# A change to a kernel

A Trainium2 kernel in raw Bass. Each change is traced through the code before it is run; then its result is given, and at the end why.

## The inputs

From the reference program:

~~~python
kernel_name = 'mk_adaln_attn_ffn_d1_seqx_r8_1b65b6'
~~~

The reference program's inputs, by name, type and shape:

~~~text
x: float32 [4, 256, 128]
cond_1024: float32 [4, 128]
L0_cond_w_q: float32 [128, 128]
L0_cond_b_q: float32 [128]
L0_cond_w_k: float32 [128, 128]
L0_cond_b_k: float32 [128]
L0_cond_w_v: float32 [128, 128]
L0_cond_b_v: float32 [128]
L0_cond_w_o: float32 [128, 128]
L0_cond_b_o: float32 [128]
L0_cond_w_f1: float32 [128, 512]
L0_cond_b_f1: float32 [512]
L0_cond_w_f2: float32 [512, 128]
L0_cond_b_f2: float32 [128]
L0_cond_w_ada: float32 [128, 768]
L0_cond_b_ada: float32 [768]
L0_attn_W_dq: float32 [128, 32]
L0_attn_W_uq: float32 [32, 128]
L0_attn_W_dkv: float32 [128, 32]
L0_attn_W_uk: float32 [32, 128]
L0_attn_W_uv: float32 [32, 128]
L0_attn_W_o: float32 [128, 128]
L0_cond2_Wx: float32 [128, 512]
L0_cond2_Wh: float32 [128, 512]
L0_cond2_b: float32 [512]
L0_ffn_w1: float32 [128, 512]
L0_ffn_b1: float32 [512]
L0_ffn_w2: float32 [512, 128]
L0_ffn_b2: float32 [128]
~~~

## The kernel

This version passes the check below. Parts that the changes do not touch are left out, as marked.

~~~python
import math
from contextlib import ExitStack
import concourse.bass as bass
from concourse import mybir
ALU = mybir.AluOpType
ACT = mybir.ActivationFunctionType
AX = mybir.AxisListType
F32 = mybir.dt.float32
F16 = mybir.dt.float16
BF16 = mybir.dt.bfloat16
B, S, D, H = 4, 256, 128, 16
HD = D // H
FF = 512
P = 128
HALVES = S // P
TILES = B * HALVES
GROUP = 4
NG = H // GROUP
FC = FF // P
VP = 32
LN_EXP = "natural_log_exp_and_others"
TANH_EXP = "exp_and_others"
EPS = 1e-7
MAX_TANH_ARG = 1.0 - 1e-5
CLIP = math.atanh(0.9999899864196777)
LN_EPS = 1e-6
TINY = EPS * EPS
SERIES_TO = 0.25
def _beta(a, b):
    return math.exp(math.lgamma(a) + math.lgamma(b) - math.lgamma(a + b))
HEADS_UP = _beta(HD / 2, 0.5) / _beta(D / 2, 0.5)
SCALE = 1.0 / math.sqrt(HD)
MASKED = -1e30
STEPS = 32
CHUNKS = S // STEPS
GW = 4 * B
H_SCALE = 4096.0
W_SCALE = 16.0
A_SCALE = H_SCALE * W_SCALE
def adaln_attention_lstm_ffn(nc, x, cond, w_q, b_q, w_k, b_k, w_v, b_v, w_o, b_o, w_f1, b_f1, w_f2, b_f2,
                             w_ada, b_ada, W_dq, W_uq, W_dkv, W_uk, W_uv, W_o, Wx, Wh, b_g, w1, b1, w2, b2, out):
    with ExitStack() as ctx:
        def sb(name, shape, dt=F32):
            return ctx.enter_context(nc.sbuf_tensor(name, shape, dt))
        def ps(name, shape, dt=F32):
            return ctx.enter_context(nc.psum_tensor(name, shape, dt))
        def sem(name):
            return ctx.enter_context(nc.semaphore(name))
        ident = sb("ident", [P, P])
        identb = sb("identb", [P, P], BF16)
        mask0 = sb("mask0", [P, GROUP, P], BF16)
        mask1 = sb("mask1", [P, 2, S], BF16)
        ones = sb("ones", [1, P])
        cond4 = sb("cond4", [B, D])
        condT = sb("condT", [P, B])
        condB = sb("condB", [P, B, P])
        ada_w = sb("ada_w", [P, 6 * D])
        ada_b = sb("ada_b", [1, 6 * D])
        ada = sb("ada", [P, B, 6, D])
        wqkv = sb("wqkv", [P, 3, D])
# ... lines 61 to 73 left out
        bg = sb("bg", [1, 4, D])
        wha = sb("wha", [P, 4, D], F16)
        whb = sb("whb", [P, 4, D], F16)
        w1s = sb("w1s", [P, FF])
        b1s = sb("b1s", [P, FC])
# ... lines 79 to 84 left out
        v_tm = sb("v_tm", [P, TILES, D])
        x1_tm = sb("x1_tm", [P, TILES, D])
        o_tm = sb("o_tm", [P, TILES, D])
        vT = sb("vT", [P, TILES, P])
        q_tm = sb("q_tm", [P, 3, TILES, H, HD])
        q_sq = sb("q_sq", [P, 3, TILES, H, HD])
        qT = sb("qT", [P, TILES, P])
        kT = sb("kT", [P, TILES, P])
        qz = sb("qz", [P, H, B * S])
        vaug = sb("vaug", [P, TILES, H, VP])
        hn = sb("hn", [P, 3, TILES, H])
        pT = sb("pT", [P, 2, GROUP * S])
        p_mla = pT[:].rearrange("p a (c n) -> p (a c) n", n=512)
        oTs = sb("oTs", [P, 2, S])
        rd = sb("rd", [P, 2, HALVES, GROUP])
        rdm = sb("rdm", [P, 2, GROUP])
        sm = sb("sm", [P, 24, TILES])
        nq = sb("nq", [P, 3, 3 * TILES])
        hn_x = tb[:].rearrange("p t n -> p (t n)")[:, 0:3 * TILES * H]
        hn_t = tb[:].rearrange("p t n -> p (t n)")[:, 512:512 + 3 * TILES * H]
        cT = q_sq[:].rearrange("p a t h d -> p (a t h d)")[0:64, 0:B * S]
        mx = sb("mx", [P, 2, GROUP])
        pt_mla = q_sq[:].rearrange("p a t h d -> p (a t h d)")[:, 1024:2048].rearrange("p (a n) -> p a n", a=2)
        gates = sb("gates", [P, 2, 5 * B])
        so = sb("so", [P, 2, B])
        pr = sb("pr", [P, 2, 2 * B])
        th = sb("th", [P, 2, B])
        ha = sb("ha", [P, 2, B], F16)
        hb = sb("hb", [P, 2, B], F16)
        h0 = sb("h0", [P, B])
        hist = v_tm[:].rearrange("p t n -> p (t n)").rearrange("p (t b) -> p t b", b=B)
# ... lines 116 to 119 left out
        bank = ps("bank", [P, 8, 512])
# ... lines 121 to 126 left out
        ld_xtb = sem("ld_xtb")
        consts = sem("consts")
        zeros = sem("zeros")
        dve = sem("dve_chain")
        act_ch = sem("act_chain")
# ... lines 132 to 137 left out
        roots_out = sem("roots_out")
        ratio_ready = sem("ratio_ready")
        ln_ready = sem("ln_ready")
        v_ready = sem("v_ready")
        v_turned = sem("v_turned")
        vT_ready = sem("vT_ready")
        qkv_mm = sem("qkv_mm")
        qkv_ready = sem("qkv_ready")
        qk_scaled = sem("qk_scaled")
        q_turned = sem("q_turned")
        qT_ready = sem("qT_ready")
        k_turned = sem("k_turned")
        kT_ready = sem("kT_ready")
        qz_group = [sem(f"qz_group{g}") for g in range(NG)]
        vaug_ready = sem("vaug_ready")
        score_mm = sem("score_mm")
        exp_done = sem("exp_done")
        pv_mm = sem("pv_mm")
        o_copied = sem("o_copied")
# ... lines 157 to 199 left out
        th_act = sem("th_act")
        p_ready = sem("p_ready")
        so_ready = sem("so_ready")
        ff_mm = sem("ff_mm")
        gel_ready = sem("gel_ready")
        y_mm = sem("y_mm")
        y_ready = sem("y_ready")
        stored = [sem("stored_even"), sem("stored_odd")]
        block = ctx.enter_context(nc.Block())
        x_tiles = x.rearrange("b (h p) d -> p (b h) d", p=P)
        x_steps = x.rearrange("b (c t) d -> b t c d", t=STEPS)
        out_steps = out.rearrange("b (c t) d -> c t b d", t=STEPS)
        def row(a):
            return a.rearrange("(a n) -> a n", a=1)
        def spread(a):
            return row(a).partition_broadcast(P).rearrange("p a n -> p (a n)") if len(row(a).partition_broadcast(P).shape) == 3 else row(a).partition_broadcast(P)
        def column(a, c):
            return a.rearrange("(c p) -> p c", c=c)
        def flat(a):
            return a.rearrange("p t n -> p (t n)")
        UNITS = [(0, g, b, 0) for g in range(NG) for b in range(B)]
        UNITS += [(1, g, b, i) for g in range(NG) for b in range(B) for i in range(2)]
        GROUPS = [(half, g, b) for half in range(HALVES) for g in range(NG) for b in range(B)]
        FIRST_UNITS = B * NG
        SECOND_UNITS = 2 * B * NG
        TAIL_FROM = 3 * SECOND_UNITS + 6
        FFN_FROM = S // 2
        FFN_EVERY = 16
        def group_of(m):
            return m if m < FIRST_UNITS else FIRST_UNITS + (m - FIRST_UNITS) // 2
        def last_unit(g):
            return g if g < FIRST_UNITS else FIRST_UNITS + 2 * (g - FIRST_UNITS) + 1
        def blocks(m):
            half, g, b, i = UNITS[m]
            if half == 0:
                return [(GROUP * g + j, j, 0) for j in range(GROUP)]
            return [(GROUP * g + 2 * i + j, 2 * i + j, kc) for j in range(2) for kc in range(2)]
        def f1_slot(f, k):
            base = (q_tm if f < 3 else q_sq)
            v = base[:].rearrange("p a t h d -> p (a t h d)")
            o = (f % 3) * B * S + 512 * k + (FF if f == 3 else 0)
            return v[:, o:o + 512]
        @block.sync
        def _(sp):
            sp.dma_start(cond4[:], cond).then_inc(ld_ada, 16)
            sp.dma_start(ada_w[:], w_ada).then_inc(ld_ada, 16)
            sp.dma_start(ada_b[:], row(b_ada)).then_inc(ld_ada, 16)
            sp.dma_start(wqkv[:, 0, :], w_q).then_inc(ld_qkv, 16)
            sp.dma_start(wqkv[:, 1, :], w_k).then_inc(ld_qkv, 16)
            sp.dma_start(wqkv[:, 2, :], w_v).then_inc(ld_qkv, 16)
            sp.dma_start(bqkv[:, 0, :], spread(b_q)).then_inc(ld_qkv, 16)
            sp.dma_start(bqkv[:, 1, :], spread(b_k)).then_inc(ld_qkv, 16)
            sp.dma_start(bqkv[:, 2, :], spread(b_v)).then_inc(ld_qkv, 16)
            sp.dma_start(wo_c[:], w_o).then_inc(ld_cff, 16)
            sp.dma_start(bo_c[:], spread(b_o)).then_inc(ld_cff, 16)
            sp.dma_start(wf1[:], w_f1).then_inc(ld_cff, 16)
            sp.dma_start(bf1_row[:], row(b_f1)).then_inc(ld_cff, 16)
            sp.dma_start(bf1_col[:], column(b_f1, FC), allow_slow_non_contiguous=True).then_inc(ld_cff, 16)
            sp.dma_start(wf2[:], w_f2.rearrange("(c p) d -> p c d", p=P)).then_inc(ld_cff, 16)
            sp.dma_start(bf2[:], spread(b_f2)).then_inc(ld_cff, 16)
            sp.dma_start(wd[:, 0, :], W_dq).then_inc(ld_mla, 16)
            sp.dma_start(wd[:, 1, :], W_dkv).then_inc(ld_mla, 16)
            sp.dma_start(wu[0:32, 0, :], W_uq).then_inc(ld_mla, 16)
            sp.dma_start(wu[32:64, 0, :], W_uk).then_inc(ld_mla, 16)
            sp.dma_start(wu[32:64, 1, :], W_uv).then_inc(ld_mla, 16)
            sp.dma_start(wo_m[:], W_o).then_inc(ld_mla, 16)
            for w_s, w_d in ((wx, Wx), (wh, Wh)):
                src = w_d.rearrange("k (g n) -> k g n", g=4)
                sp.dma_start(w_s[:, 0, :], src[:, 2, :]).then_inc(ld_rnn, 16)
                sp.dma_start(w_s[:, 1:3, :], src[:, 0:2, :]).then_inc(ld_rnn, 16)
                sp.dma_start(w_s[:, 3, :], src[:, 3, :]).then_inc(ld_rnn, 16)
            bsrc = row(b_g).rearrange("a (g n) -> a g n", g=4)
            sp.dma_start(bg[:, 0, :], bsrc[:, 2, :]).then_inc(ld_rnn, 16)
            sp.dma_start(bg[:, 1:3, :], bsrc[:, 0:2, :]).then_inc(ld_rnn, 16)
            sp.dma_start(bg[:, 3, :], bsrc[:, 3, :]).then_inc(ld_rnn, 16)
            sp.dma_start(w1s[:], w1).then_inc(ld_rnn, 16)
            sp.dma_start(b1s[:], column(b1, FC), allow_slow_non_contiguous=True).then_inc(ld_rnn, 16)
            sp.dma_start(w2s[:], w2.rearrange("(c p) d -> p c d", p=P)).then_inc(ld_rnn, 16)
            sp.dma_start(b2s[:], row(b2)).then_inc(ld_rnn, 16)
            for bb in range(B):
                sp.dma_start(x_tb[bb:P:B, :, :], x_steps[bb]).then_inc(ld_xtb, 16)
            sp.wait_ge(zeros, 2)
            sp.wait_ge(qT_ready, 2)
            for h in range(H):
                sp.dma_start(qz[h * HD:(h + 1) * HD, h, :], flat(qT[h * HD:(h + 1) * HD])).then_inc(qz_group[h // GROUP], 16)
            sp.wait_ge(mq_ready, 2)
            sp.wait_ge(score_mm, 2 * B * NG)
            for h in range(H):
                sp.dma_start(qz[h * HD:(h + 1) * HD, h, :], flat(qT[h * HD:(h + 1) * HD])).then_inc(qz_group[h // GROUP], 16)
            for c in range(CHUNKS):
                sp.wait_ge(y_ready, c + 1)
                sp.dma_start(out_steps[c], o_sb[:, c % 2, :]).then_inc(stored[c % 2], 16)
            for k in range(2):
                sp.wait_ge(stored[k], 8 * CHUNKS)
        @block.gpsimd
        def _(pool):
            nc.gpsimd.memset(ident[:], 0.0).then_inc(consts, 1)
            nc.gpsimd.memset(mask0[:], 0.0).then_inc(consts, 1)
            nc.gpsimd.memset(mask1[:], 0.0).then_inc(consts, 1)
            nc.gpsimd.memset(ones[:], 1.0).then_inc(consts, 1)
            pool.wait_ge(consts, 4)
            nc.gpsimd.affine_select(out=ident[:], in_=ident[:], compare_op=ALU.not_equal, fill=1.0, base=0,
                                    pattern=[[-1, P]], channel_multiplier=1).then_inc(consts, 1)
            nc.gpsimd.affine_select(out=mask0[:], in_=mask0[:], compare_op=ALU.is_ge, fill=MASKED, base=0,
                                    pattern=[[0, GROUP], [-1, P]], channel_multiplier=1).then_inc(consts, 1)
            nc.gpsimd.affine_select(out=mask1[:], in_=mask1[:], compare_op=ALU.is_ge, fill=MASKED, base=P,
                                    pattern=[[0, 2], [-1, S]], channel_multiplier=1).then_inc(consts, 1)
            pool.wait_ge(consts, 7)
            nc.gpsimd.tensor_copy(identb[:], ident[:]).then_inc(consts, 1)
            nc.gpsimd.memset(vaug[:], 0.0).then_inc(zeros, 1)
            nc.gpsimd.memset(qz[:], 0.0).then_inc(zeros, 1)
        @block.scalar
        def _(act):
            act.dma_start(x_tm[:], x_tiles).then_inc(ld_x, 16)
            taken = [0, 0]
            def col(k):
                return sm[:, k, :]
            def root(a, y):
                taken[0] += 1
                act.wait_ge(roots_in, taken[0])
                nc.scalar.activation(y, a, ACT.Ln).then_inc(act_ch, 1)
                taken[1] += 1
                act.wait_ge(act_ch, taken[1])
                nc.scalar.activation(y, y, ACT.Exp, scale=-0.5).then_inc(roots_out, 1)
            def front_roots(k):
                root(col(4), col(21))
                act.wait_ge(ratio_ready, k)
                nc.scalar.activation(col(7), col(6), ACT.Ln).then_inc(ln_ready, 1)
                root(col(4), col(21))
            def join_roots(k):
                root(col(23), col(11))
                root(col(23), col(15))
                nc.scalar.preload_act_table_set(TANH_EXP)
                act.wait_ge(tanh_in, k)
                nc.scalar.activation(col(14), col(12), ACT.Tanh).then_inc(tanh_out, 1)
            nc.scalar.preload_act_table_set(LN_EXP)
            front_roots(1)
            for bb in range(B):
                act.wait_ge(ada_mm, bb + 1)
                nc.scalar.activation(ada[:, bb].rearrange("p s d -> p (s d)"),
                                     bank[:, 2 * bb:2 * bb + 2, :].rearrange("p k n -> p (k n)")[:, 0:6 * D], ACT.Copy).then_inc(ada_ready, 1)
            root(col(23), col(10))
            for k in range(2):
                act.wait_ge(v_turned, k + 1)
                nc.scalar.activation(vT[:, 4 * k:4 * k + 4, :].rearrange("p t n -> p (t n)"), bank[:, k, :], ACT.Copy).then_inc(vT_ready, 1)
            act.wait_ge(qkv_ready, TILES)
            nc.scalar.activation(q_sq[:].rearrange("p a t h d -> p (a t h d)"),
                                 q_tm[:].rearrange("p a t h d -> p (a t h d)"), ACT.Square).then_inc(squares, 1)
            root(nq[:, 1, :], nq[:, 0, :])
            root(hn_x, hn[:].rearrange("p a t h -> p (a t h)"))
            for k in range(2):
                act.wait_ge(q_turned, k + 1)
                nc.scalar.activation(qT[:, 4 * k:4 * k + 4, :].rearrange("p t n -> p (t n)"), bank[:, k, :], ACT.Copy).then_inc(qT_ready, 1)
            act.wait_ge(ld_rnn, 16 * 13)
            for w in (wx, bg):
                for g0, g1, f in ((0, 3, .5), (3, 4, 1.)):
                    nc.scalar.mul(w[:, g0:g1, :], w[:, g0:g1, :], A_SCALE * f).then_inc(w_ready, 1)
            for g0, g1, f in ((0, 3, .5), (3, 4, 1.)):
                nc.scalar.mul(wh[:, g0:g1, :], wh[:, g0:g1, :], W_SCALE * f).then_inc(w_ready, 1)
            act.wait_ge(w_ready, 6)
            nc.scalar.activation(wha[:].rearrange("p g n -> p (g n)"), wh[:].rearrange("p g n -> p (g n)"), ACT.Copy).then_inc(w_ready, 1)
            nc.scalar.mul(h0[:], condT[:], H_SCALE).then_inc(w_ready, 1)
            for w in range(2 * B * NG):
                act.wait_ge(score_mm, w + 1)
                if w >= 2:
                    act.wait_ge(pv_mm, w - 1)
                pair = w % 2
                nc.scalar.activation(pT[:, pair, :], bank[:, 2 * pair:2 * pair + 2, :].rearrange("p k n -> p (k n)"),
                                     ACT.Exp, scale=SCALE).then_inc(exp_done, 1)
            for k in range(2):
                act.wait_ge(oT_mm, k + 1)
                nc.scalar.activation(vT[:, 4 * k:4 * k + 4, :].rearrange("p t n -> p (t n)"), bank[:, k, :], ACT.Copy).then_inc(oT_ready, 1)
            join_roots(1)
            nc.scalar.preload_act_table_set(LN_EXP)
            front_roots(2)
            root(col(23), col(10))
            for k in range(2):
                act.wait_ge(v_turned, 3 + k)
                nc.scalar.activation(vT[:, 4 * k:4 * k + 4, :].rearrange("p t n -> p (t n)"), bank[:, k, :], ACT.Copy).then_inc(vT_ready, 1)
            for t in range(TILES):
                act.wait_ge(f1n_mm, t + 1)
                nc.scalar.activation(q_sq[:].rearrange("p a t h d -> p (a t h d)")[:, 0:FF], bank[:, 4 + t % 2, :], ACT.Square,
                                     accum_out=sm[:, 20, t:t + 1]).then_inc(f1_norm, 1)
                act.wait_ge(f1_norm, t + 1)
            root(col(23), col(20))
            join_roots(2)
            for k in range(2):
                act.wait_ge(co_turned, k + 1)
                nc.scalar.activation(vT[:, 4 * k:4 * k + 4, :].rearrange("p t n -> p (t n)"), bank[:, k, :], ACT.Copy).then_inc(co_ready, 1)
            for k in range(2):
                act.wait_ge(c_mm, k + 1)
                nc.scalar.activation(cT[:, 512 * k:512 * k + 512], bank[0:64, 2 + k, :], ACT.Copy).then_inc(c_ready, 1)
            for k in range(2):
                act.wait_ge(u_mm, k + 1)
                nc.scalar.mul(flat(qT[:, 4 * k:4 * k + 4, :]), bank[:, k, :], SCALE).then_inc(mq_ready, 1)
            def m_exp(m):
                act.wait_ge(mx_ready, m + 1)
                if m >= 2:
                    act.wait_ge(mt_mm, m - 1)
                n = P * (UNITS[m][0] + 1)
                for j in range(512 // n):
                    ins = nc.scalar.activation(p_mla[:, m % 2, j * n:(j + 1) * n], bank[:, m % 2, j * n:(j + 1) * n],
                                               ACT.Exp, bias=mx[:, m % 2, j:j + 1])
                ins.then_inc(mp_ready, 1)
            for m in range(FIRST_UNITS):
                m_exp(m)
            def gelu(c):
                act.wait_ge(ff_mm, c + 1)
                if c >= 2:
                    act.wait_ge(y_mm, c - 1)
                for f in range(FC):
                    ins = nc.scalar.activation(gel[:, c % 2, f, :], bank[:, c % 2, f * P:(f + 1) * P], ACT.Gelu,
                                               scale=1.0 / H_SCALE, bias=b1s[:, f:f + 1])
                ins.then_inc(gel_ready, 1)
            def act_jobs(t):
                m, w = divmod(t, 3)
                if w == 0 and 1 <= m <= SECOND_UNITS:
                    yield lambda: m_exp(FIRST_UNITS + m - 1)
                if t >= FFN_FROM and (t - FFN_FROM) % FFN_EVERY == 3 and (t - FFN_FROM) // FFN_EVERY < CHUNKS - 1:
                    yield lambda: gelu((t - FFN_FROM) // FFN_EVERY)
            for t in range(S):
                k = t % 2
                src = bank[:, 6 + (t // STEPS) % 2, (t % STEPS) * GW:(t % STEPS + 1) * GW]
                if t == 0:
                    act.wait_ge(c_new, 1)
                act.wait_ge(gates_mm, t + 1)
                nc.scalar.activation(gates[:, k, 0:GW], src, ACT.Tanh, scale=1.0 / A_SCALE).then_inc(gates_act, 1)
                act.wait_ge(c_new, t + 2)
                nc.scalar.activation(th[:, k, :], gates[:, 1 - k, 4 * B:5 * B], ACT.Tanh, scale=0.5).then_inc(th_act, 1)
                for job in act_jobs(t):
                    job()
            gelu(CHUNKS - 1)
        @block.vector
        def _(vec):
            counts = {}
            def step(ins, signal=None):
                s = dve if signal is None else signal
                ins.then_inc(s, 1)
                counts[id(s)] = counts.get(id(s), 0) + 1
                vec.wait_ge(s, counts[id(s)])
            V = nc.vector
            def wide(a):
                return a.unsqueeze(2).to_broadcast([P, TILES, D])
# ... lines 443 to 448 left out
            def col(k):
                return sm[:, k, :]
            def rsqrt(a, y, t):
                vec.wait_ge(roots_out, counts[id(roots_in)])
                step(V.tensor_tensor(t, y, y, ALU.mult))
                step(V.scalar_tensor_tensor(t, t, -0.5, a, ALU.mult, ALU.mult))
                step(V.scalar_tensor_tensor(y, t, 1.5, y, ALU.add, ALU.mult))
            def front(src, part):
# ... lines 457 to 496 left out
                step(V.tensor_scalar(col(10), col(10), CLIP, 1.0, ALU.mult, ALU.min))
            def join(src, part, dst, signal):
                step(V.tensor_tensor(tb[:], ta[:], ta[:], ALU.mult))
                step(V.tensor_reduce(col(11), tb[:], AX.X, ALU.add))
# ... lines 501 to 535 left out
            for t in range(TILES):
                vec.wait_ge(qkv_mm, t + 1)
                V.scalar_tensor_tensor(q_tm[:, :, t].rearrange("p a h d -> p a (h d)"),
                                       bank[:, 2 + t % 4, 0:3 * D].rearrange("p (a n) -> p a n", a=3), sm[:, 10, t:t + 1],
                                       bqkv[:], ALU.mult, ALU.add).then_inc(qkv_ready, 1)
            vec.wait_ge(squares, 1)
            hn_f = hn[:].rearrange("p a t h -> p (a t) h")
            hn_g = hn[:].rearrange("p a t h -> p (a t h)")
            q_f = q_tm[:].rearrange("p a t h d -> p (a t h) d")
            step(V.tensor_reduce(hn_g, q_sq[:].rearrange("p a t h d -> p (a t h) d"), AX.X, ALU.add))
            step(V.tensor_reduce(nq[:, 0, :], hn_f, AX.X, ALU.add))
            step(V.tensor_scalar(nq[:, 1, :], nq[:, 0, :], TINY, None, ALU.max), roots_in)
            rsqrt(nq[:, 1, :], nq[:, 0, :], nq[:, 2, :])
            step(V.tensor_scalar(nq[:, 0, :], nq[:, 0, :], CLIP, 1.0, ALU.mult, ALU.min))
            step(V.tensor_scalar(nq[:, 0, :], nq[:, 0, :], HEADS_UP, None, ALU.mult))
            step(V.tensor_scalar(hn_x, hn_g, TINY, None, ALU.max), roots_in)
            rsqrt(hn_x, hn_g, hn_t)
            step(V.tensor_scalar(hn_g, hn_g, CLIP, None, ALU.mult))
            step(V.tensor_tensor(hn_f, hn_f, nq[:, 0, :].unsqueeze(2).to_broadcast([P, 3 * TILES, H]), ALU.min))
            n = 2 * TILES * H
            step(V.tensor_tensor(q_f[:, 0:n, :], q_f[:, 0:n, :], hn_g[:, 0:n].unsqueeze(2).to_broadcast([P, n, HD]), ALU.mult), qk_scaled)
            vec.wait_ge(zeros, 2)
            step(V.tensor_tensor(vaug[:].rearrange("p t h v -> p (t h) v")[:, :, 0:HD], q_f[:, n:n + TILES * H, :],
                                 hn_g[:, n:n + TILES * H].unsqueeze(2).to_broadcast([P, TILES * H, HD]), ALU.mult))
            step(V.memset(vaug[:, :, :, HD:HD + 1], HEADS_UP), vaug_ready)
            vec.wait_ge(w_ready, 8)
            step(V.tensor_tensor(whb[:], wh[:], wha[:], ALU.subtract), h_ready)
            for k in range(2):
                vec.wait_ge(k_turned, k + 1)
                V.tensor_copy(flat(kT[:, 4 * k:4 * k + 4, :]), bank[:, 2 + k, :]).then_inc(kT_ready, 1)
            def o_copy(u):
                vec.wait_ge(pv_mm, 2 * u + 2)
                if u >= 2:
                    vec.wait_ge(o_turned, u - 1)
                V.tensor_copy(oTs[:, u % 2, :], bank[:, 4 + u % 2, 0:S]).then_inc(o_copied, 1)
            def o_norm(u):
                vec.wait_ge(o_turned, u + 1)
                g, bb = divmod(u, B)
                tr = bank[:, 6 + u % 2, 0:S].rearrange("p (h j v) -> p h j v", h=HALVES, j=GROUP)
                step(V.reciprocal(rd[:, u % 2], tr[:, :, :, HD]))
                o4 = o_tm[:].rearrange("p t (g j d) -> p t g j d", g=NG, d=HD)
                V.tensor_tensor(o4[:, HALVES * bb:HALVES * bb + HALVES, g], tr[:, :, :, 0:HD],
                                rd[:, u % 2].unsqueeze(3).to_broadcast([P, HALVES, GROUP, HD]), ALU.mult).then_inc(o_normed, 1)
            for u in range(B * NG):
                o_copy(u)
                if u:
                    o_norm(u - 1)
            o_norm(B * NG - 1)
            vec.wait_ge(ld_cff, 16 * 7)
            vec.wait_ge(attn_mm, 1)
            step(V.tensor_tensor(ta[:], bank[:, 2:4, :].rearrange("p k (t n) -> p (k t) n", n=D),
                                 bo_c[:].unsqueeze(1).to_broadcast([P, TILES, D]), ALU.add))
            join(x_tm, 2, x1_tm, dve)
            front(x1_tm, 3)
# ... lines 590 to 605 left out
            for k in range(2):
                vec.wait_ge(u_mm, 3 + k)
                V.tensor_copy(flat(kT[:, 4 * k:4 * k + 4, :]), bank[:, 2 + k, :]).then_inc(mk_ready, 1)
            for k in range(2):
                vec.wait_ge(mv_mm, k + 1)
                V.tensor_copy(vaug[:, 4 * k:4 * k + 4, :, 0:HD], bank[:, 4 + k, :].rearrange("p (t h d) -> p t h d", t=4, h=H)).then_inc(mv_ready, 1)
            def m_max(m):
                half = UNITS[m][0]
                n = P * (half + 1)
                vec.wait_ge(ms_mm, m + 1)
                if m >= 2:
                    vec.wait_ge(mp_ready, m - 1)
                V.tensor_reduce(mx[:, m % 2, 0:512 // n], bank[:, m % 2, :].rearrange("p (j n) -> p j n", n=n), AX.X, ALU.max,
                                negate=True).then_inc(mx_ready, 1)
            def m_weights(m):
                vec.wait_ge(mt_mm, m + 1)
                if m >= 2:
                    vec.wait_ge(mpv_mm, m - 1)
                V.tensor_copy(pt_mla[:, m % 2, :], bank[:, 2 + m % 2, :]).then_inc(mt_ready, 1)
            def m_out(g):
                vec.wait_ge(mpv_mm, last_unit(g) + 1)
                if g >= 2:
                    vec.wait_ge(mo_turned, g - 1)
                V.tensor_copy(oTs[:, g % 2, 0:P], bank[:, 4, 0:P]).then_inc(mo_copied, 1)
            def m_norm(g):
                half, hg, b = GROUPS[g]
                vec.wait_ge(mo_turned, g + 1)
                tr = bank[:, 5, 0:P].rearrange("p (j v) -> p j v", j=GROUP)
                step(V.reciprocal(rdm[:, g % 2], tr[:, :, HD]))
                o4 = o_tm[:].rearrange("p t (g j d) -> p t g j d", g=NG, d=HD)
                V.tensor_tensor(o4[:, HALVES * b + half, hg], tr[:, :, 0:HD],
                                rdm[:, g % 2].unsqueeze(2).to_broadcast([P, GROUP, HD]), ALU.mult).then_inc(mo_normed, 1)
            def m_oT(half):
                vec.wait_ge(moT_mm, half + 1)
                V.tensor_copy(oT[:, half * 512:half * 512 + 512].rearrange("p (t b) -> p t b", b=B),
                              bank[:, 0, :].rearrange("p (b t) -> p t b", b=B)).then_inc(moT_ready, 1)
            def m_x1(half):
                vec.wait_ge(x1_mm, half + 1)
                V.tensor_copy(x1T[:, half * 512:half * 512 + 512], bank[:, 1, :]).then_inc(x1_ready, 1)
# ... lines 645 to 659 left out
            def result(c):
                vec.wait_ge(y_mm, c + 1)
                vec.wait_ge(ld_xtb, 64)
                if c >= 2:
                    vec.wait_ge(stored[c % 2], 16 * (c // 2))
                V.tensor_tensor(o_sb[:, c % 2, :], bank[:, 2 + c % 2, 0:D], x_tb[:, c, :], ALU.add).then_inc(y_ready, 1)
            def vec_jobs(t):
# ... lines 667 to 677 left out
                if t == TAIL_FROM + 10:
                    yield lambda: m_x1(1)
                if t >= FFN_FROM and (t - FFN_FROM) % FFN_EVERY == 12 and (t - FFN_FROM) // FFN_EVERY < CHUNKS - 1:
                    yield lambda: result((t - FFN_FROM) // FFN_EVERY)
            for t in range(S):
                k = t % 2
# ... lines 684 to 691 left out
                V.tensor_tensor(hs, so[:, k, :], th[:, k, :], ALU.mult).then_inc(hist_ready, 1)
                vec.wait_ge(hist_ready, t + 1)
                V.tensor_tensor(hb[:, k, :], hs, ha[:, k, :], ALU.subtract).then_inc(hb_ready, 1)
                for job in vec_jobs(t):
                    job()
            result(CHUNKS - 1)
        @block.tensor
        def _(pe):
            T = nc.tensor
            pe.wait_ge(consts, 8)
            pe.wait_ge(ld_ada, 48)
            T.transpose(bank[:, 0, 0:B], cond4[:], ident[0:B, 0:B]).then_inc(cond_t, 1)
            pe.wait_ge(cond_bc, 1)
            pe.wait_ge(dve, 2)
            for bb in range(B):
                for k, (a, z) in enumerate(((0, 512), (512, 6 * D))):
                    T.matmul(bank[:, 2 * bb + k, 0:z - a], condB[:, bb, :], ada_w[:, a:z], start=True, stop=False)
                    ins = T.matmul(bank[:, 2 * bb + k, 0:z - a], ones[:], ada_b[:, a:z], start=False, stop=True)
                ins.then_inc(ada_mm, 1)
            def turn8(src, base, signal):
                for k in range(2):
                    for t in range(4):
                        ins = T.transpose(bank[:, base + k, t * P:(t + 1) * P], src(4 * k + t), ident[:])
                    ins.then_inc(signal, 1)
            pe.wait_ge(v_ready, 1)
            pe.wait_ge(ada_ready, B)
            turn8(lambda t: v_tm[:, t, :], 0, v_turned)
            pe.wait_ge(ld_qkv, 96)
            for t in range(TILES):
                pe.wait_ge(vT_ready, 1 + t // 4)
                if t >= 4:
                    pe.wait_ge(qkv_ready, t - 3)
                T.matmul(bank[:, 2 + t % 4, 0:3 * D], vT[:, t, :], wqkv[:].rearrange("p a n -> p (a n)"), start=True, stop=True).then_inc(qkv_mm, 1)
            pe.wait_ge(qk_scaled, 1)
            turn8(lambda t: q_tm[:, 0, t].rearrange("p h d -> p (h d)"), 0, q_turned)
            turn8(lambda t: q_tm[:, 1, t].rearrange("p h d -> p (h d)"), 2, k_turned)
            def scores(w):
                u, kc = divmod(w, 2)
                g, bb = divmod(u, B)
                if w >= 2:
                    pe.wait_ge(exp_done, w - 1)
                for j in range(2):
                    h = GROUP * g + 2 * j
                    ins = T.matmul(bank[:, 2 * (w % 2) + j, :], kT[:, HALVES * bb + kc, :], qz[:, h:h + 2, bb * S:(bb + 1) * S],
                                   start=True, stop=True)
                ins.then_inc(score_mm, 1)
            def values(w):
                u, kc = divmod(w, 2)
                g, bb = divmod(u, B)
                pe.wait_ge(exp_done, w + 1)
                if kc == 0 and u >= 2:
                    pe.wait_ge(o_copied, u - 1)
                for j in range(GROUP):
                    ins = T.matmul(bank[VP * j:VP * j + VP, 4 + u % 2, 0:S], vaug[:, HALVES * bb + kc, GROUP * g + j, :],
                                   pT[:, w % 2, j * S:(j + 1) * S], start=(kc == 0), stop=(kc == 1), tile_position=(0, VP * j))
                ins.then_inc(pv_mm, 1)
            def o_turn(u):
                pe.wait_ge(o_copied, u + 1)
                if u >= 2:
                    pe.wait_ge(o_normed, u - 1)
                for half in range(HALVES):
                    ins = T.transpose(bank[:, 6 + u % 2, half * P:(half + 1) * P], oTs[:, u % 2, half * P:(half + 1) * P], ident[:])
                ins.then_inc(o_turned, 1)
            pe.wait_ge(qT_ready, 2)
            pe.wait_ge(kT_ready, 2)
            pe.wait_ge(qz_group[0], 16 * GROUP)
            pe.wait_ge(vaug_ready, 1)
            N = 2 * B * NG
            scores(0)
            for w in range(N):
                if w + 1 < N:
                    if (w + 1) % (2 * B) == 0:
                        pe.wait_ge(qz_group[(w + 1) // (2 * B)], 16 * GROUP)
                    scores(w + 1)
                values(w)
                if w % 2 == 0 and w >= 2:
                    o_turn(w // 2 - 1)
            o_turn(B * NG - 1)
            pe.wait_ge(o_normed, B * NG)
            turn8(lambda t: o_tm[:, t, :], 0, oT_mm)
            pe.wait_ge(ld_cff, 16 * 7)
            for t in range(TILES):
                pe.wait_ge(oT_ready, 1 + t // 4)
                ins = T.matmul(bank[:, 2 + t // 4, (t % 4) * P:(t % 4 + 1) * P], vT[:, t, :], wo_c[:], start=True, stop=True)
            ins.then_inc(attn_mm, 1)
            pe.wait_ge(v_ready, 2)
            turn8(lambda t: v_tm[:, t, :], 0, v_turned)
            pe.wait_ge(vT_ready, 4)
            for f in range(FC):
                for k in range(2):
# ... lines 782 to 784 left out
                    T.matmul(bank[:, 2 + i % 2, :], wf1[:, f * P:(f + 1) * P], vT[:, 4 * k:4 * k + 4, :].rearrange("p t n -> p (t n)"),
                             start=True, stop=True).then_inc(f1_mm, 1)
                    t = i
                    if t >= 2:
                        pe.wait_ge(f1_norm, t - 1)
                    T.matmul(bank[:, 4 + t % 2, :], vT[:, t, :], wf1[:], start=True, stop=False)
                    T.matmul(bank[:, 4 + t % 2, :], ones[:], bf1_row[:], start=False, stop=True).then_inc(f1n_mm, 1)
            pe.wait_ge(f1_ready, 2 * FC)
            for t in range(TILES):
# ... lines 794 to 800 left out
            for k in range(2):
                pe.wait_ge(co_ready, k + 1)
                T.matmul(bank[0:64, 2 + k, :], wd[:].rearrange("p a n -> p (a n)"), flat(vT[:, 4 * k:4 * k + 4, :]),
                         start=True, stop=True).then_inc(c_mm, 1)
            pe.wait_ge(c_ready, 2)
            for j in range(2):
                for k in range(2):
                    T.matmul(bank[:, 2 * j + k, :], wu[32 * j:32 * j + 32, 0, :], cT[32 * j:32 * j + 32, 512 * k:512 * k + 512],
                             start=True, stop=True).then_inc(u_mm, 1)
            for k in range(2):
                for t in range(4):
# ... lines 812 to 815 left out
            def m_scores(m, part=None):
                half, g, b, i = UNITS[m]
                n = P * (half + 1)
                per = 512 // n
                if part in (None, 0):
                    if m >= 2:
                        pe.wait_ge(mp_ready, m - 1)
                    T.matmul(bank[:, m % 2, :], identb[:], (mask0, mask1)[half][:], start=True, stop=True)
                js = range(per) if part is None else [part]
                for j in js:
                    h = GROUP * g + 2 * i + j
                    ins = T.matmul(bank[:, m % 2, j * n:(j + 1) * n], qz[:, h, b * S + half * P:b * S + half * P + P],
                                   kT_flat[:, b * S:b * S + n], start=False, stop=True, skip_group_check=True)
                if js[-1] == per - 1:
                    ins.then_inc(ms_mm, 1)
            def m_turn(m):
                pe.wait_ge(mp_ready, m + 1)
                if m >= 2:
                    pe.wait_ge(mt_ready, m - 1)
                for i in range(4):
                    ins = T.transpose(bank[:, 2 + m % 2, i * P:(i + 1) * P], p_mla[:, m % 2, i * P:(i + 1) * P], ident[:])
                ins.then_inc(mt_mm, 1)
            def m_values(m):
                half, _, b, _ = UNITS[m]
                g = group_of(m)
                pe.wait_ge(mt_ready, m + 1)
                if g >= 1:
                    pe.wait_ge(mo_copied, g)
                for i, (h, j, kc) in enumerate(blocks(m)):
                    ins = T.matmul(bank[VP * j:VP * j + VP, 4, 0:P], vaug[:, HALVES * b + kc, h, :], pt_mla[:, m % 2, i * P:(i + 1) * P],
                                   start=(kc == 0), stop=(kc == half), tile_position=(0, VP * j))
                ins.then_inc(mpv_mm, 1)
            def m_back(g):
                pe.wait_ge(mo_copied, g + 1)
                if g >= 1:
                    pe.wait_ge(mo_normed, g)
                T.transpose(bank[:, 5, 0:P], oTs[:, g % 2, 0:P], ident[:]).then_inc(mo_turned, 1)
            def m_turn_out(half):
                pe.wait_ge(mo_normed, (half + 1) * FIRST_UNITS)
                for b in range(B):
                    ins = T.transpose(bank[:, 0, b * P:(b + 1) * P], o_tm[:, HALVES * b + half, :], ident[:])
                ins.then_inc(moT_mm, 1)
            def m_x1(half, c):
                if c == 0:
                    pe.wait_ge(moT_ready, half + 1)
                i = half * 4 + c
                T.matmul(bank[:, 1, c * P:(c + 1) * P], wo_m[:], oT[:, i * P:(i + 1) * P], start=True, stop=False)
                ins = T.matmul(bank[:, 1, c * P:(c + 1) * P], x_tb[:, i, :], ident[:], start=False, stop=True)
                if c == 3:
                    ins.then_inc(x1_mm, 1)
            pe.wait_ge(mv_ready, 2)
            pe.wait_ge(mq_ready, 2)
            pe.wait_ge(mk_ready, 2)
            pe.wait_ge(qz_group[0], 16 * 2 * GROUP)
            m_scores(0)
            for m in range(FIRST_UNITS):
                if m + 1 < FIRST_UNITS:
                    if (m + 1) % B == 0:
                        pe.wait_ge(qz_group[(m + 1) // B], 16 * 2 * GROUP)
                    m_scores(m + 1)
                if m >= 1:
                    m_values(m - 1)
                m_turn(m)
                if m >= 2:
                    m_back(m - 2)
            m_values(FIRST_UNITS - 1)
            m_back(FIRST_UNITS - 2)
            m_back(FIRST_UNITS - 1)
# ... lines 884 to 889 left out
            def inputs_of(c, g):
                acc = bank[:, 6 + c % 2, :].rearrange("p (t g b) -> p t g b", g=4, b=B)
                if g == 0 and c == 4:
                    pe.wait_ge(x1_ready, 2)
                T.matmul(acc[:, :, g, :], bg[:, g, :], ones[:].rearrange("a (t b) -> a t b", b=B), start=(g == 0), stop=True,
                         skip_group_check=True)
                T.matmul(acc[:, :, g, :], wx[:, g, :], x1T[:, c * P:(c + 1) * P], start=False, stop=True, skip_group_check=True)
            def ffn_up(c, fs=range(FC)):
                pe.wait_ge(hist_ready, STEPS * (c + 1))
                if c >= 2:
                    pe.wait_ge(gel_ready, c - 1)
                for f in fs:
                    ins = T.matmul(bank[:, c % 2, f * P:(f + 1) * P], w1s[:, f * P:(f + 1) * P],
                                   hist[:, c * STEPS:(c + 1) * STEPS, :].rearrange("p t b -> p (t b)"), start=True, stop=True)
                if fs[-1] == FC - 1:
                    ins.then_inc(ff_mm, 1)
            def ffn_down(c, part=(0, 1, 2)):
                pe.wait_ge(gel_ready, c + 1)
                if c >= 2:
                    pe.wait_ge(y_ready, c - 1)
                y = bank[:, 2 + c % 2, 0:D]
                if 0 in part:
                    T.matmul(y, ones[:], b2s[:], start=True, stop=False)
                    T.matmul(y, oT[:, c * P:(c + 1) * P], wo_m[:], start=False, stop=False)
                for f in (f for p in part if p for f in (2 * p - 2, 2 * p - 1)):
                    ins = T.matmul(y, gel[:, c % 2, f, :], w2s[:, f, :], start=False, stop=(f == FC - 1))
                if 2 in part:
                    ins.then_inc(y_mm, 1)
# ... lines 918 to 947 left out
                def add(w, h):
                    for g in range(4):
                        ins = T.matmul(acc[:, g * B:(g + 1) * B], w[:, g, :], h, start=False, stop=True, skip_group_check=True)
                    return ins
# ... lines 952 to 962 left out
_INS = ['x', 'cond_1024', 'L0_cond_w_q', 'L0_cond_b_q', 'L0_cond_w_k', 'L0_cond_b_k', 'L0_cond_w_v', 'L0_cond_b_v',
# ... lines 964 to 966 left out
def kernel(**inputs):
# ... lines 968 to 972 left out
    for name in _INS:
        a = np.ascontiguousarray(inputs[name])
        arrays[f"in_{name}"] = a
        args.append(nc.dram_tensor(f"in_{name}", a.shape, mybir.dt.from_np(a.dtype), kind="ExternalInput").ap())
    args.append(nc.dram_tensor("out_y", (B, S, D), F32, kind="ExternalOutput").ap())
# ... lines 978 to 981 left out
~~~

## The check

Each version is built for the chip and then run in the instruction-level simulator with its race detector on. The run must end, and the outputs must be finite and agree with the reference within bounds. A version can fail by a data race, a semaphore race, a deadlock, NaN or inf, wrong values, a read of memory that it has not written, or a refusal by the build. The simulator fills memory that was never written with NaN and refuses most reads of bytes that still belong to an earlier tile. The race detector takes semaphore waits and drains, with what follows from them, as order. Queue order serves between TensorE's matmuls and transposes, except in the row-tile case below; on another engine it does not order a compute instruction's write after an earlier compute instruction's read, whatever the distance. It also counts as data races, when nothing orders them, two engines on one PSUM bank and 32-partition quadrant, reads included; two matmuls from different row tiles of one tiling mode into one bank and quadrant; and two Pool instructions in which different Q7 cores both read or both write the same 16 partitions, the cores being counted from each operand's start partition. A wait on an engine's compute instruction covers its earlier compute instructions. Most reads of SBUF or PSUM bytes last written under another tensor's name are refused, padding included.

## Change 1, to the kernel above

~~~diff
--- before.py
+++ after.py
@@ -31,6 +31,8 @@
 HEADS_UP = _beta(HD / 2, 0.5) / _beta(D / 2, 0.5)
 SCALE = 1.0 / math.sqrt(HD)
 MASKED = -1e30
+QK_SCALE = 1024.0
+SLOTS = 4
 STEPS = 32
 CHUNKS = S // STEPS
 GW = 4 * B
@@ -48,6 +50,7 @@
             return ctx.enter_context(nc.semaphore(name))
         ident = sb("ident", [P, P])
         identb = sb("identb", [P, P], BF16)
+        identh = sb("identh", [P, P], F16)
         mask0 = sb("mask0", [P, GROUP, P], BF16)
         mask1 = sb("mask1", [P, 2, S], BF16)
         ones = sb("ones", [1, P])
@@ -91,6 +94,10 @@
         qT = sb("qT", [P, TILES, P])
         kT = sb("kT", [P, TILES, P])
         qz = sb("qz", [P, H, B * S])
+        pairs = qz[:].rearrange("p h n -> p (h n)").bitcast(F16)
+        kS, qS = (pairs[:, i * NG * B * S:(i + 1) * NG * B * S].rearrange("p (g n) -> p g n", g=NG) for i in range(2))
+        k_pair, q_pair = (pairs[:, i * TILES * H * SLOTS * HD:(i + 1) * TILES * H * SLOTS * HD].rearrange(
+            "p (t h s d) -> p (t h) s d", t=TILES, s=SLOTS, d=HD) for i in range(2, 4))
         vaug = sb("vaug", [P, TILES, H, VP])
         hn = sb("hn", [P, 3, TILES, H])
         pT = sb("pT", [P, 2, GROUP * S])
@@ -144,6 +151,10 @@
         qkv_mm = sem("qkv_mm")
         qkv_ready = sem("qkv_ready")
         qk_scaled = sem("qk_scaled")
+        k_high = sem("k_high")
+        q_high = sem("q_high")
+        k_low = sem("k_low")
+        q_low = sem("q_low")
         q_turned = sem("q_turned")
         qT_ready = sem("qT_ready")
         k_turned = sem("k_turned")
@@ -206,6 +217,9 @@
         y_ready = sem("y_ready")
         stored = [sem("stored_even"), sem("stored_odd")]
         block = ctx.enter_context(nc.Block())
+        qk_f = q_tm[:].rearrange("p a t h d -> p (a t h) d")
+        def doubled(a):
+            return a.unsqueeze(2).to_broadcast([P, TILES * H, 2, HD])
         x_tiles = x.rearrange("b (h p) d -> p (b h) d", p=P)
         x_steps = x.rearrange("b (c t) d -> b t c d", t=STEPS)
         out_steps = out.rearrange("b (c t) d -> c t b d", t=STEPS)
@@ -279,11 +293,7 @@
             for bb in range(B):
                 sp.dma_start(x_tb[bb:P:B, :, :], x_steps[bb]).then_inc(ld_xtb, 16)
             sp.wait_ge(zeros, 2)
-            sp.wait_ge(qT_ready, 2)
-            for h in range(H):
-                sp.dma_start(qz[h * HD:(h + 1) * HD, h, :], flat(qT[h * HD:(h + 1) * HD])).then_inc(qz_group[h // GROUP], 16)
             sp.wait_ge(mq_ready, 2)
-            sp.wait_ge(score_mm, 2 * B * NG)
             for h in range(H):
                 sp.dma_start(qz[h * HD:(h + 1) * HD, h, :], flat(qT[h * HD:(h + 1) * HD])).then_inc(qz_group[h // GROUP], 16)
             for c in range(CHUNKS):
@@ -306,7 +316,9 @@
                                     pattern=[[0, 2], [-1, S]], channel_multiplier=1).then_inc(consts, 1)
             pool.wait_ge(consts, 7)
             nc.gpsimd.tensor_copy(identb[:], ident[:]).then_inc(consts, 1)
+            nc.gpsimd.tensor_copy(identh[:], ident[:]).then_inc(consts, 1)
             nc.gpsimd.memset(vaug[:], 0.0).then_inc(zeros, 1)
+            pool.wait_ge(score_mm, 2 * B * NG)
             nc.gpsimd.memset(qz[:], 0.0).then_inc(zeros, 1)
         @block.scalar
         def _(act):
@@ -347,9 +359,13 @@
                                  q_tm[:].rearrange("p a t h d -> p (a t h d)"), ACT.Square).then_inc(squares, 1)
             root(nq[:, 1, :], nq[:, 0, :])
             root(hn_x, hn[:].rearrange("p a t h -> p (a t h)"))
-            for k in range(2):
-                act.wait_ge(q_turned, k + 1)
-                nc.scalar.activation(qT[:, 4 * k:4 * k + 4, :].rearrange("p t n -> p (t n)"), bank[:, k, :], ACT.Copy).then_inc(qT_ready, 1)
+            act.wait_ge(qk_scaled, 1)
+            nc.scalar.activation(k_pair[:, :, 0:SLOTS:2, :], doubled(qk_f[:, TILES * H:2 * TILES * H, :]), ACT.Copy).then_inc(k_high, 1)
+            act.wait_ge(qk_scaled, 2)
+            nc.scalar.activation(q_pair[:, :, 0:2, :], doubled(qk_f[:, 0:TILES * H, :]), ACT.Copy).then_inc(q_high, 1)
+            for g in range(NG):
+                act.wait_ge(q_turned, g + 1)
+                nc.scalar.activation(qS[:, g, :], bank[:, NG + g, :].bitcast(F16), ACT.Copy).then_inc(qT_ready, 1)
             act.wait_ge(ld_rnn, 16 * 13)
             for w in (wx, bg):
                 for g0, g1, f in ((0, 3, .5), (3, 4, 1.)):
@@ -365,7 +381,7 @@
                     act.wait_ge(pv_mm, w - 1)
                 pair = w % 2
                 nc.scalar.activation(pT[:, pair, :], bank[:, 2 * pair:2 * pair + 2, :].rearrange("p k n -> p (k n)"),
-                                     ACT.Exp, scale=SCALE).then_inc(exp_done, 1)
+                                     ACT.Exp, scale=SCALE / QK_SCALE ** 2).then_inc(exp_done, 1)
             for k in range(2):
                 act.wait_ge(oT_mm, k + 1)
                 nc.scalar.activation(vT[:, 4 * k:4 * k + 4, :].rearrange("p t n -> p (t n)"), bank[:, k, :], ACT.Copy).then_inc(oT_ready, 1)
@@ -552,17 +568,24 @@
             rsqrt(hn_x, hn_g, hn_t)
             step(V.tensor_scalar(hn_g, hn_g, CLIP, None, ALU.mult))
             step(V.tensor_tensor(hn_f, hn_f, nq[:, 0, :].unsqueeze(2).to_broadcast([P, 3 * TILES, H]), ALU.min))
-            n = 2 * TILES * H
-            step(V.tensor_tensor(q_f[:, 0:n, :], q_f[:, 0:n, :], hn_g[:, 0:n].unsqueeze(2).to_broadcast([P, n, HD]), ALU.mult), qk_scaled)
-            vec.wait_ge(zeros, 2)
-            step(V.tensor_tensor(vaug[:].rearrange("p t h v -> p (t h) v")[:, :, 0:HD], q_f[:, n:n + TILES * H, :],
-                                 hn_g[:, n:n + TILES * H].unsqueeze(2).to_broadcast([P, TILES * H, HD]), ALU.mult))
+            n = TILES * H
+            for a in (1, 0):
+                V.scalar_tensor_tensor(q_f[:, a * n:a * n + n, :], q_f[:, a * n:a * n + n, :], QK_SCALE,
+                                       hn_g[:, a * n:a * n + n].unsqueeze(2).to_broadcast([P, n, HD]), ALU.mult, ALU.mult).then_inc(qk_scaled, 1)
+            vec.wait_ge(qk_scaled, 2)
+            vec.wait_ge(k_high, 1)
+            V.tensor_tensor(k_pair[:, :, 1:SLOTS:2, :], doubled(q_f[:, n:2 * n, :]), k_pair[:, :, 0:SLOTS:2, :], ALU.subtract).then_inc(k_low, 1)
+            vec.wait_ge(q_high, 1)
+            V.tensor_tensor(q_pair[:, :, 2:SLOTS, :], doubled(q_f[:, 0:n, :]), q_pair[:, :, 0:2, :], ALU.subtract).then_inc(q_low, 1)
+            vec.wait_ge(zeros, 1)
+            step(V.tensor_tensor(vaug[:].rearrange("p t h v -> p (t h) v")[:, :, 0:HD], q_f[:, 2 * n:3 * n, :],
+                                 hn_g[:, 2 * n:3 * n].unsqueeze(2).to_broadcast([P, TILES * H, HD]), ALU.mult))
             step(V.memset(vaug[:, :, :, HD:HD + 1], HEADS_UP), vaug_ready)
             vec.wait_ge(w_ready, 8)
             step(V.tensor_tensor(whb[:], wh[:], wha[:], ALU.subtract), h_ready)
-            for k in range(2):
-                vec.wait_ge(k_turned, k + 1)
-                V.tensor_copy(flat(kT[:, 4 * k:4 * k + 4, :]), bank[:, 2 + k, :]).then_inc(kT_ready, 1)
+            for g in range(NG):
+                vec.wait_ge(k_turned, g + 1)
+                V.tensor_copy(kS[:, g, :], bank[:, g, :].bitcast(F16)).then_inc(kT_ready, 1)
             def o_copy(u):
                 vec.wait_ge(pv_mm, 2 * u + 2)
                 if u >= 2:
@@ -698,7 +721,7 @@
         @block.tensor
         def _(pe):
             T = nc.tensor
-            pe.wait_ge(consts, 8)
+            pe.wait_ge(consts, 9)
             pe.wait_ge(ld_ada, 48)
             T.transpose(bank[:, 0, 0:B], cond4[:], ident[0:B, 0:B]).then_inc(cond_t, 1)
             pe.wait_ge(cond_bc, 1)
@@ -722,28 +745,36 @@
                 if t >= 4:
                     pe.wait_ge(qkv_ready, t - 3)
                 T.matmul(bank[:, 2 + t % 4, 0:3 * D], vT[:, t, :], wqkv[:].rearrange("p a n -> p (a n)"), start=True, stop=True).then_inc(qkv_mm, 1)
-            pe.wait_ge(qk_scaled, 1)
-            turn8(lambda t: q_tm[:, 0, t].rearrange("p h d -> p (h d)"), 0, q_turned)
-            turn8(lambda t: q_tm[:, 1, t].rearrange("p h d -> p (h d)"), 2, k_turned)
+            for pair, low, base, signal in ((k_pair, k_low, 0, k_turned), (q_pair, q_low, NG, q_turned)):
+                pe.wait_ge(low, 1)
+                stacks = pair.rearrange("p (t g j) s d -> p t g (j s d)", t=TILES, g=NG)
+                for g in range(NG):
+                    for t in range(TILES):
+                        ins = T.transpose(bank[:, base + g, :].bitcast(F16)[:, t * P:(t + 1) * P], stacks[:, t, g], identh[:])
+                    ins.then_inc(signal, 1)
             def scores(w):
-                u, kc = divmod(w, 2)
+                u, pair = divmod(w, 2)
                 g, bb = divmod(u, B)
                 if w >= 2:
                     pe.wait_ge(exp_done, w - 1)
-                for j in range(2):
-                    h = GROUP * g + 2 * j
-                    ins = T.matmul(bank[:, 2 * (w % 2) + j, :], kT[:, HALVES * bb + kc, :], qz[:, h:h + 2, bb * S:(bb + 1) * S],
-                                   start=True, stop=True)
+                for kc in range(HALVES):
+                    for i in range(2):
+                        first = SLOTS * HD * (2 * pair + i)
+                        rows = slice(first, first + SLOTS * HD)
+                        ins = T.matmul(bank[:, 2 * (w % 2) + i, kc * S:(kc + 1) * S], kS[rows, g, bb * S + kc * P:bb * S + (kc + 1) * P],
+                                       qS[rows, g, bb * S:(bb + 1) * S], start=True, stop=True, tile_position=(first, 0))
                 ins.then_inc(score_mm, 1)
             def values(w):
-                u, kc = divmod(w, 2)
+                u, pair = divmod(w, 2)
                 g, bb = divmod(u, B)
                 pe.wait_ge(exp_done, w + 1)
-                if kc == 0 and u >= 2:
+                if pair == 0 and u >= 2:
                     pe.wait_ge(o_copied, u - 1)
-                for j in range(GROUP):
-                    ins = T.matmul(bank[VP * j:VP * j + VP, 4 + u % 2, 0:S], vaug[:, HALVES * bb + kc, GROUP * g + j, :],
-                                   pT[:, w % 2, j * S:(j + 1) * S], start=(kc == 0), stop=(kc == 1), tile_position=(0, VP * j))
+                for kc in range(HALVES):
+                    for i in range(2):
+                        j = 2 * pair + i
+                        ins = T.matmul(bank[VP * j:VP * j + VP, 4 + u % 2, 0:S], vaug[:, HALVES * bb + kc, GROUP * g + j, :],
+                                       pT[:, w % 2, (2 * i + kc) * S:(2 * i + kc + 1) * S], start=(kc == 0), stop=(kc == 1), tile_position=(0, VP * j))
                 ins.then_inc(pv_mm, 1)
             def o_turn(u):
                 pe.wait_ge(o_copied, u + 1)
@@ -752,16 +783,13 @@
                 for half in range(HALVES):
                     ins = T.transpose(bank[:, 6 + u % 2, half * P:(half + 1) * P], oTs[:, u % 2, half * P:(half + 1) * P], ident[:])
                 ins.then_inc(o_turned, 1)
-            pe.wait_ge(qT_ready, 2)
-            pe.wait_ge(kT_ready, 2)
-            pe.wait_ge(qz_group[0], 16 * GROUP)
+            pe.wait_ge(qT_ready, NG)
+            pe.wait_ge(kT_ready, NG)
             pe.wait_ge(vaug_ready, 1)
             N = 2 * B * NG
             scores(0)
             for w in range(N):
                 if w + 1 < N:
-                    if (w + 1) % (2 * B) == 0:
-                        pe.wait_ge(qz_group[(w + 1) // (2 * B)], 16 * GROUP)
                     scores(w + 1)
                 values(w)
                 if w % 2 == 0 and w >= 2:
@@ -866,12 +894,12 @@
             pe.wait_ge(mv_ready, 2)
             pe.wait_ge(mq_ready, 2)
             pe.wait_ge(mk_ready, 2)
-            pe.wait_ge(qz_group[0], 16 * 2 * GROUP)
+            pe.wait_ge(qz_group[0], 16 * GROUP)
             m_scores(0)
             for m in range(FIRST_UNITS):
                 if m + 1 < FIRST_UNITS:
                     if (m + 1) % B == 0:
-                        pe.wait_ge(qz_group[(m + 1) // B], 16 * 2 * GROUP)
+                        pe.wait_ge(qz_group[(m + 1) // B], 16 * GROUP)
                     m_scores(m + 1)
                 if m >= 1:
                     m_values(m - 1)
~~~

### Trace

**Step 1. The hunks in order.**
- Constants QK_SCALE and SLOTS.
- SBUF identh, F16, 256 bytes per partition.
- F16 views of qz: kS, qS, k_pair, q_pair.
- Semaphores k_high, q_high, k_low, q_low.
- Helpers qk_f, doubled.
- SP: the first qz fill and the score_mm wait are removed.
- Pool: identh copy (consts reaches 9); the qz memset moves behind score_mm 32.
- ACT: high halves, qS copies from banks 4-7, new Exp scale.
- DVE: scaling split in two, low halves, zeros wait 2 to 1, kS copies from banks 0-3.
- PE: consts 9, F16 transposes, row-tiled scores, values by head pair, qz_group counts halved.

**Step 2. Do the views fit and stay apart?** qz has 16*1024 F32, or 32768 F16 per partition. `NG * B * S` is 4096, so kS is 0..4096 and qS 4096..8192. `TILES * H * SLOTS * HD` is 8*16*4*8 = 4096, so k_pair is 8192..12288 and q_pair 12288..16384. All are disjoint, inside qz, and under its name.

**Step 3. DVE scaling.** The loop `for a in (1, 0)` scales k in q_f[128:256], then q in q_f[0:128]. The regions are disjoint. hn_g was finished by a step that waits, and ACT's Square read of q_tm by `squares`. ACT waits `qk_scaled` 1 for k and 2 for q, matching the order. The old step counted qk_scaled in counts; no printed later step uses it.

**Step 4. Are all pair bytes written before the transposes read them?** ACT writes k slots 0 and 2, then k_high. DVE waits qk_scaled 2 and k_high 1, then writes slots 1 and 3 as value minus high. For q, ACT writes slots 0,1 and DVE 2,3 after q_high. k_low therefore implies k_high. PE waits `low` before each set, so all four slots are there. The shapes are [P,128,2,8] with at most three free dims, which `o4`/`tr` in o_norm already use. Mixed F32/F16 inputs are in SBUF. Each instruction reads slots other than those it writes.

Slot products: k is (h,l,h,l), q is (h,h,l,l). The sum is kh·qh + kl·qh + kh·ql + kl·ql, the whole product.

**Step 5. Does F16 overflow?** hn_g is 1/norm times CLIP, then a min, so a head vector's norm is at most about 6.1. Times 1024 that is about 6250, below 65504. The low part is a few units at most and well above F16's floor where it matters. The scores carry 1024 squared, and `SCALE / QK_SCALE ** 2` removes it. Values stay right.

**Step 6. Transposes.** `stacks[:, t, g]` is [128, 128] F16 with rows (j s d), so head j occupies rows 32j..32j+31. The output is `bank[:, base + g, :].bitcast(F16)`, 1024 F16 wide; t = 7 ends at 1024, exactly one bank. The Trainium skill's PSUM page says a 2-byte transpose writes two slots as one aligned word and lands correctly for unit step, even runs and 4-byte starts. Starts are at 256t bytes and runs are 128, so that holds. identh is F16 and ready by consts 9: 4 memsets, 3 selects, 2 copies.

**Step 7. Banks around the transposes.** k goes to 0-3, q to 4-7. Banks 0,1 were read by ACT for vT (PE waited vT_ready 2); banks 2-5 by DVE's qkv instructions, before k_low in DVE order; 6,7 by ACT before ada_ready 4. DVE reads bank g after k_turned g+1 and ACT bank 4+g after q_turned g+1, while PE is writing only later banks. Closed by those waits.

**Step 8. Scores, by hand.** w=0: pair 0, banks 0,1, rows 0 and 32. w=1: pair 1, banks 2,3, rows 64 and 96. w=2 returns to banks 0,1 with rows 0 and 32; w=31 uses banks 2,3 with rows 64 and 96. Do two row tiles ever share a bank? `2 * (w % 2) + i` equals `first`/32 every time, because pair is w%2. Bank j is written by row tile 32j only, for both kc. The earlier full-height transposes there are separated by `kT_ready` NG. WAR: scores(w) waits exp_done w-1, which is exp(w-2), the last reader of those banks. Operands are 32-row F16, out is 128 by 256 at columns kc*256; both kc matmuls are single start/stop groups, so the second's clearing of bits costs no data.

kS columns `bb*S + kc*P` match tile 2bb+kc. q columns are bb*256.

**Step 9. Exp and values.** Exp flattens two banks to i*512 + kc*256 + query; values reads `(2 * i + kc) * S`, the same place. ACT waits pv_mm w-1 before rewriting pT[w%2], which covers values(w-2). Each head's kc 0 then kc 1 accumulate in its own quadrant VP*j. o_copied is waited at pair 0 and PE order carries it to pair 1. o_copy waits 2u+2, both pairs. For u=15 that is 32, the last.

**Step 10. The moved memset.** Could it erase bytes still in use, or deadlock? Pool waits score_mm 32; the last score depends on no zeros above 1, since `vec.wait_ge(zeros, 1)` needs only the vaug memset issued earlier. PE's scores follow qT_ready 4 and kT_ready 4, so ACT's and DVE's writes are complete, and the transposes and scores that read qz are earlier PE instructions. Then zeros 2 releases SP, which also waits mq_ready 2 and refills the diagonal blocks. The removed score_mm wait is implied by zeros 2. SP's earlier loads were already issued, so nothing needed is behind this wait. vaug's memset remains before its DVE write.

**Step 11. Counts.** Each qz_group now gets four DMAs, 64 = 16*GROUP, matching m_scores' waits at groups 0 to 3 (m+1 = 4, 8, 12). qT and kT are written in the MLA part before being read there. Some waits are in left-out lines, on which nothing is concluded.

**Step 12. Cycles between ACT and DVE.** ACT: k_high, q_high, then q_turned, then w_ready. DVE: low halves, vaug, w_ready 8, then kS. PE's q transposes wait only q_low, not kT_ready. No cycle. Row 96 as a row start is among 0/32/64/96, which the skill's TensorE page allows.

**Step 13. Weighing.** No fault was found. The riskiest new access is the row-tiled score matmuls sharing PSUM; `2 * (w % 2) + i` with `first = SLOTS * HD * (2 * pair + i)` gives each bank one row tile. Next is the moved memset, closed by `pool.wait_ge(score_mm, 2 * B * NG)`. Remaining doubt is in builder rules for the bitcast views. The forecast is a pass.

Verdict before the run: it passes the check (chance of passing: 86 in 100).

### Result

The version passed the check.

## Why change 1 passed

A near version failed with a data race:

~~~text
PsumBankConflict: PSUM bank conflict (core 0): PE WRITE(bank) and the earlier PE WRITE(bank) both use PSUM bank 0, partitions 0-31, and nothing orders them: the earlier instruction is PE instruction #98 and engine PE is only synchronized with PE instructions through #97. PSUM collision: two Tensor Engine matmuls from different row tiles (stationary operands at SBUF partitions 0 and 32, tiling mode 32x128) write the same PSUM bank quadrant (partitions 0-127 and 0-127) without ordering. The PE array runs different row tiles of one tiling mode concurrently; on trn2 this is NRT error 1004 (PSUM_COLLISION) at 4 or more fp32 columns per matmul and silently wrong sums at 1-2 columns.
[cut]
~~~

From that version to this one:

~~~diff
--- before.py
+++ after.py
@@ -754,22 +754,26 @@
                     ins.then_inc(signal, 1)
             def scores(w):
-                u, kc = divmod(w, 2)
+                u, pair = divmod(w, 2)
                 g, bb = divmod(u, B)
                 if w >= 2:
                     pe.wait_ge(exp_done, w - 1)
-                for j in range(GROUP):
-                    rows = slice(SLOTS * HD * j, SLOTS * HD * (j + 1))
-                    ins = T.matmul(bank[:, 2 * (w % 2) + j // 2, (j % 2) * S:(j % 2 + 1) * S], kS[rows, g, bb * S + kc * P:bb * S + (kc + 1) * P],
-                                   qS[rows, g, bb * S:(bb + 1) * S], start=True, stop=True, tile_position=(SLOTS * HD * j, 0))
+                for kc in range(HALVES):
+                    for i in range(2):
+                        first = SLOTS * HD * (2 * pair + i)
+                        rows = slice(first, first + SLOTS * HD)
+                        ins = T.matmul(bank[:, 2 * (w % 2) + i, kc * S:(kc + 1) * S], kS[rows, g, bb * S + kc * P:bb * S + (kc + 1) * P],
+                                       qS[rows, g, bb * S:(bb + 1) * S], start=True, stop=True, tile_position=(first, 0))
                 ins.then_inc(score_mm, 1)
             def values(w):
-                u, kc = divmod(w, 2)
+                u, pair = divmod(w, 2)
                 g, bb = divmod(u, B)
                 pe.wait_ge(exp_done, w + 1)
-                if kc == 0 and u >= 2:
+                if pair == 0 and u >= 2:
                     pe.wait_ge(o_copied, u - 1)
-                for j in range(GROUP):
-                    ins = T.matmul(bank[VP * j:VP * j + VP, 4 + u % 2, 0:S], vaug[:, HALVES * bb + kc, GROUP * g + j, :],
-                                   pT[:, w % 2, j * S:(j + 1) * S], start=(kc == 0), stop=(kc == 1), tile_position=(0, VP * j))
+                for kc in range(HALVES):
+                    for i in range(2):
+                        j = 2 * pair + i
+                        ins = T.matmul(bank[VP * j:VP * j + VP, 4 + u % 2, 0:S], vaug[:, HALVES * bb + kc, GROUP * g + j, :],
+                                       pT[:, w % 2, (2 * i + kc) * S:(2 * i + kc + 1) * S], start=(kc == 0), stop=(kc == 1), tile_position=(0, VP * j))
                 ins.then_inc(pv_mm, 1)
             def o_turn(u):
~~~

The change is likeliest to break where scores become 32-row matmuls, because the PE array runs different row tiles concurrently. The deciding rule is in the message and on the Trainium skill's PSUM page: two matmuls from different row tiles of one tiling mode may not write one bank and quadrant unordered.

In the passing version `first = SLOTS * HD * (2 * pair + i)` picks the row tile and `2 * (w % 2) + i` the bank. Since `pair` equals `w % 2`, banks 0, 1, 2, 3 only ever take score matmuls from rows 0, 32, 64, 96. The two `kc` matmuls in a bank share a row tile, so queue order serves.

The near version wrote head j to bank `2 * (w % 2) + j // 2` with `tile_position=(SLOTS * HD * j, 0)`. Heads 0 and 1 then put row tiles 0 and 32 into bank 0, in different columns. The message names exactly that: bank 0, stationary operands at partitions 0 and 32, mode 32x128. The earlier instruction, #98, is likely the j = 0 matmul of `scores(0)`, and the later write its j = 1 matmul: 1 + 16 + 8 + 8 + 64 = 97 PE instructions come before them, so #97, the last one ordered, is likely the last F16 transpose.

Regrouping a step by head pair instead of by key half also required `values` to read `(2 * i + kc) * S`, which it does.

The trace in hindsight. Step 8 decided it: it asked whether two row tiles share a bank and closed that with the bank and row formulas. The near version's failure shows this was the real risk. The pass settles, for the simulator, step 13's doubt about the builder accepting the bitcast views, and agrees with steps 6 and 10 on the F16 transposes and the moved memset. Step 11 left waits in omitted lines open and rested nothing on them. A run on a chip: not run.

To carry over. When matmuls are split into row tiles, list the row start and PSUM bank of each one that nothing orders: different row tiles of one tiling mode need different banks (or quadrants), or a wait or an explicit drain between them, and disjoint columns do not help.
